# A change to a kernel

A Trainium2 kernel in Tile for eight cores. Each change is traced through the code before it is run; then its result is given, and at the end why.

## The inputs

From the reference program:

~~~python
kernel_name = 'mk_prb_d2_jaxref_r4_7aa8d6'
~~~

The reference program's inputs, by name, type and shape, before any split over the cores:

~~~text
L0_attn_x: bfloat16 [2, 2048, 256]
L0_attn_w_qkv: bfloat16 [256, 768]
L0_attn_w_out: bfloat16 [256, 256]
L0_ffn_w1: bfloat16 [1024, 256]
L0_ffn_b1: bfloat16 [1024]
L0_ffn_w2: bfloat16 [256, 1024]
L0_ffn_b2: bfloat16 [256]
L1_attn_time_mix_k: bfloat16 [256]
L1_attn_time_mix_v: bfloat16 [256]
L1_attn_time_mix_r: bfloat16 [256]
L1_attn_W_k: bfloat16 [256, 256]
L1_attn_W_v: bfloat16 [256, 256]
L1_attn_W_r: bfloat16 [256, 256]
L1_attn_W_o: bfloat16 [256, 256]
L1_attn_time_decay: bfloat16 [256]
L1_attn_time_first: bfloat16 [256]
L1_ffn_router: bfloat16 [256, 8]
L1_ffn_experts_gate: bfloat16 [8, 256, 128]
L1_ffn_experts_up: bfloat16 [8, 256, 128]
L1_ffn_experts_down: bfloat16 [8, 128, 256]
L1_ffn_shared_gate: bfloat16 [256, 256]
L1_ffn_shared_up: bfloat16 [256, 256]
L1_ffn_shared_down: bfloat16 [256, 256]
~~~

## The kernel

This version passes the check below. Parts that the changes do not touch are left out, as marked.

~~~python
import numpy as np
import ml_dtypes
import concourse.bass as bass
import concourse.tile as tile
from concourse import mybir
F32 = mybir.dt.float32
BF = mybir.dt.bfloat16
I32 = mybir.dt.int32
ALU = mybir.AluOpType
ACTF = mybir.ActivationFunctionType
P = 128
NCH = 4
CH = 512
BLK = 128
HB = BLK + 1
SL = 130
GROUPS = [list(range(8))]
NEG = -1.0e30
ONES = float(np.array([1.0, 1.0], ml_dtypes.bfloat16).view(np.float32)[0])
def input_shard_spec():
    return {"L0_attn_x": ("core_a", None, None)}
def _tables():
    T, D = 2048, 16
    inv = 1.0 / (10000.0 ** (np.arange(0, D, 2, dtype=np.float32) / np.float32(D)))
    fr = np.outer(np.arange(T, dtype=np.float32), inv.astype(np.float32)).astype(np.float32)
    cos, sin = np.cos(fr).T, np.sin(fr).T
    c16 = np.repeat(cos, 2, axis=0)
    s16 = np.repeat(sin, 2, axis=0).copy()
    s16[0::2] *= -1.0
    tq = np.tile(np.concatenate([c16, s16], 0), (4, 1))
    tc_ = np.tile(c16, (8, 1))
    ts_ = np.tile(s16, (8, 1))
    return [np.ascontiguousarray(a).astype(ml_dtypes.bfloat16) for a in (tq, tc_, ts_)]
class CountedPE:
    def __init__(self, eng):
        self.eng, self.cols = eng, 0.0
    def matmul(self, out, lhsT, rhs, **kw):
        part = lhsT.partition_size() / 128.0 if out.partition_size() > 32 else 0.25
        self.cols += part * out.free_size()
        return self.eng.matmul(out, lhsT=lhsT, rhs=rhs, **kw)
    def transpose(self, out, src, ident):
        self.cols += out.free_size()
        return self.eng.transpose(out, src, ident)
def kernel(tc, ins, outs):
    nc = tc.nc
    out = outs[0]
    V, S, G, SY = nc.vector, nc.scalar, nc.gpsimd, nc.sync
    PE = CountedPE(nc.tensor)
# ... lines 49 to 62 left out
    with ctx:
        cp = ctx.enter_context(tc.sbuf_pool(name="const", bufs=1))
        wk = ctx.enter_context(tc.sbuf_pool(name="work", bufs=2))
        pp = ctx.enter_context(tc.sbuf_pool(name="probs", bufs=5))
        ps_s = ctx.enter_context(tc.psum_pool(name="ps_s", bufs=2))
        ps_pv = ctx.enter_context(tc.psum_pool(name="ps_pv", bufs=1))
        ps_mm = ctx.enter_context(tc.psum_pool(name="ps_mm", bufs=3))
        def mm_tile():
            return ps_mm.tile([P, 512], F32, name="mm")
        def tr_tile():
            t = ps_mm.tile([P, 1024], BF, name="trp", tag="mm")
            return t
        ET = mybir.EngineType
        ctx.enter_context(tc.manual_schedule(engines={ET.PE, ET.Activation, ET.DVE, ET.Pool, ET.SP}))
        def after(inst, dep):
            tc.add_manual_dep(inst.ins if hasattr(inst, "ins") else inst, (dep.ins if hasattr(dep, "ins") else dep).name,
                              mybir.DependencyInfo(mybir.DependencyClass.Sync, mybir.DependencyReason.DATA), reason="order")
        xo = cp.tile([P, 4, 256], BF, name="xo")
        for c in range(4):
            (SY if c == 0 else G).dma_start(out=xo[:, c, :], in_=x[bass.ds(j * BLK + CH * c, BLK), :])
        cst = cp.tile([P, 3 * P], BF, name="cst")
        SY.dma_start(out=cst[:], in_=cst_d[:, :])
        ident, causal, onesm = cst[:, 0:P], cst[:, P:2 * P], cst[:, 2 * P:3 * P]
        wqkv = ins["L0_attn_w_qkv"]
        wraw = cp.tile([P, 2, 3, 64], BF, name="wraw")
        for s in range(3):
            S.dma_start(out=wraw[:, :, s, :], in_=wqkv.rearrange("(k p) c -> p k c", p=P)[:, :, bass.ds(j * 64 + 256 * s, 64)])
        tq = cp.tile([P, 2048], BF, name="tq")
        tcos = cp.tile([P, 2048], BF, name="tcos")
        tsin = cp.tile([P, 2048], BF, name="tsin")
        def rope_load(c):
            for d, t in ((tq_d, tq), (tc_d, tcos), (ts_d, tsin)):
                SY.dma_start(out=t[:, CH * c:CH * (c + 1)], in_=d[:, CH * c:CH * (c + 1)])
        rope_load(0)
        w1n = cp.tile([P, 8, 256], BF, name="w1n")
        def mid_loads(dep):
            after(SY.dma_start(out=w1n[:], in_=ins["L0_ffn_w1"].rearrange("(n p) d -> p n d", p=P)), dep)
            rope_load(1)
        w2n = cp.tile([P, 2, 1024], BF, name="w2n")
        xh = cp.tile([4, 256], BF, name="xh")
        hm = cp.tile([P, 4], F32, name="hm")
        vecb = cp.tile([P, 24], BF, name="vecb")
        vec = cp.tile([P, 24], F32, name="vec")
        wn = cp.tile([P, 4, 2, 256], BF, name="wn")
        wout = cp.tile([P, 4, 256], BF, name="wout")
        gate = cp.tile([P, 2, 8, P], BF, name="gate")
        up = cp.tile([P, 2, 8, P], BF, name="up")
        down = cp.tile([P, 8, 256], BF, name="down")
        sgu = cp.tile([P, 2, 2, 256], BF, name="sgu")
        sdown = cp.tile([P, 2, 256], BF, name="sdown")
        rout = cp.tile([P, 2, 8], BF, name="rout")
        rout32 = cp.tile([P, 2, 8], F32, name="rout32")
# ... lines 115 to 117 left out
        def mid2_loads(dep):
# ... lines 119 to 123 left out
            for i, n in enumerate(("W_k", "W_v", "W_r", "W_o")):
                SY.dma_start(out=wn[:, i, :, :], in_=ins["L1_attn_" + n].rearrange("(n p) d -> p n d", p=P))
            SY.dma_start(out=xh[0:1, :], in_=x[bass.ds((j * BLK + 2047) % 2048, 1), :])
            for c in range(1, 4):
                SY.dma_start(out=xh[c:c + 1, :], in_=x[bass.ds(j * BLK + (CH * c - 1), 1), :])
            for hh in range(4):
                SY.dma_start(out=wout[32 * hh:32 * hh + 16, :, :],
                             in_=ins["L0_attn_w_out"].rearrange("(g r) c -> r g c", r=64)[16 * hh:16 * hh + 16, :, :])
            rope_load(2)
        def late_loads(dep):
            after(SY.dma_start(out=hm[:], in_=hm_d[bass.ds(pid, 1), :, :].rearrange("a p f -> (a p) f")), dep)
            SY.dma_start(out=rout[:], in_=ins["L1_ffn_router"].rearrange("(k p) e -> p k e", p=P))
            for t, n in ((gate, "experts_gate"), (up, "experts_up")):
                for k in range(2):
                    SY.dma_start(out=t[:, k, :, :], in_=ins["L1_ffn_" + n][:, k * P:(k + 1) * P, :].rearrange("e p d -> p e d"))
            SY.dma_start(out=down[:], in_=ins["L1_ffn_experts_down"].rearrange("e p d -> p e d"))
            for i, n in enumerate(("shared_gate", "shared_up")):
                SY.dma_start(out=sgu[:, i, :, :], in_=ins["L1_ffn_" + n].rearrange("(k p) d -> p k d", p=P))
            SY.dma_start(out=sdown[:], in_=ins["L1_ffn_shared_down"].rearrange("(k p) d -> p k d", p=P))
            rope_load(3)
        def rsqrt(vin, shape, pool, nm):
            y = pool.tile(shape, F32, name=nm + "y")
            V.tensor_scalar(y[:], vin, 1e-5, None, op0=ALU.add)
            G.tensor_tensor(y[:], y[:], neg_half[:], op=ALU.pow)
            return y
        wqk = cp.tile([P, 2, 3, 4, 32], BF, name="wqk")
        def wqk_prep():
            for k in range(2):
                q4 = wraw[:, k, 0, :].rearrange("p (h d) -> p h d", d=16)
                k4 = wraw[:, k, 1, :].rearrange("p (h d) -> p h d", d=16)
                for dst, lo, src, sw in ((0, 0, q4, 0), (0, 16, q4, 1), (1, 0, k4, 0), (1, 16, k4, 0), (2, 0, k4, 1), (2, 16, k4, 1)):
                    o = wqk[:, k, dst, :, lo:lo + 16]
                    if sw:
                        G.tensor_copy(o[:, :, 0:16:2], src[:, :, 1:16:2])
                        V.tensor_copy(o[:, :, 1:16:2], src[:, :, 0:16:2])
                    else:
                        (V if lo == 0 else G).tensor_copy(o, src)
        qT = cp.tile([P, 2048], BF, name="qT")
        kTz = [cp.tile([P, 2048], BF, name=f"kT{i}") for i in range(2)]
        half_mask = cp.tile([P, 2], F32, name="half_mask")
        head_ones = cp.tile([P, 4], BF, name="head_ones")
        head_mask = cp.tile([P, 4], F32, name="head_mask")
        nrm = cp.tile([P, 4], F32, name="nrm")
        obuf = cp.tile([P, 3 * CH], BF, name="obuf")
        vv = cp.tile([P, 16, 4, 32], BF, name="vv")
        xs = [cp.tile([P, 2, P], BF, name=f"xs{c}") for c in range(4)]
        xg = [cp.tile([P, 8, 2, P], BF, name=f"xg{c}") for c in range(4)]
        xlast = cp.tile([P, 40, 2], BF, name="xlast")
        eps = cp.tile([P, 1], F32, name="eps")
        V.memset(eps[:], 1e-5)
        neg_half = cp.tile([P, 2], F32, name="neg_half")
        V.memset(neg_half[:], -0.5)
        def ownln(c0, c1, between=None):
            n_ = c1 - c0
            st = wk.tile([P, n_, 6], F32, name=f"st{c0}", bufs=1)
            mv = wk.tile([P, n_, 2], F32, name=f"mv{c0}", bufs=1)
# ... lines 180 to 183 left out
            rs = wk.tile([P, n_], F32, name=f"rs{c0}", bufs=1)
            S.activation(rs[:], mv[:, :, 1], ACTF.Sqrt, bias=eps[:])
            if between is not None:
                between()
            V.reciprocal(rs[:], rs[:])
            xn = wk.tile([P, n_, 256], BF, name=f"xn{c0}", bufs=1)
            for n in range(n_):
                V.tensor_scalar(xn[:, n, :], xo[:, c0 + n, :], mv[:, n, 0:1], rs[:, n:n + 1], op0=ALU.subtract, op1=ALU.mult)
            for n in range(n_):
                tp = tr_tile()
                for m in range(2):
                    PE.transpose(tp[:, m * P:(m + 1) * P], xn[:, n, m * P:(m + 1) * P], ident)
                last = S.copy(xs[c0 + n][:], tp[:, 0:256].rearrange("p (m t) -> p m t", m=2))
            return last
        def xgather(c):
            with tc.collective(replica_groups=GROUPS, shared_outs=[xg[c][:]], sems=1) as cc:
                (sem,) = cc.sems
                inc = cc.remote_dma_broadcast_einops(xg[c][:], xs[c][:], remote_sem=sem, repeat="R p k t -> S p R k t")
                cc.wait_inc(sem, inc, acquire=[xg[c][:]])
        def xlast_copy(c):
            return G.tensor_copy(xlast[:, 8 + 8 * c:16 + 8 * c, :], xg[c][:, :, :, P - 1])
        def prep(c):
            tcols = slice(CH * c, CH * (c + 1))
            def xr(k):
                return xg[c][:, bass.ds(grp * 4, 4), k, :]
            def proj(w):
                pt = mm_tile()
                for k in range(2):
                    PE.matmul(pt[:], lhsT=wqk[:, k, w, :, :].rearrange("p h d -> p (h d)"), rhs=xr(k), start=(k == 0), stop=(k == 1))
                return pt
            V.tensor_tensor(qT[:, tcols], proj(0)[:], tq[:, tcols], op=ALU.mult)
            yield 1
            ka = wk.tile([P, CH], BF, name="ka", bufs=1)
            V.tensor_tensor(ka[:], proj(1)[:], tcos[:, tcols], op=ALU.mult)
            yield 1
            kb = wk.tile([P, CH], BF, name="kb", bufs=1)
            V.tensor_tensor(kb[:], proj(2)[:], tsin[:, tcols], op=ALU.mult)
            V.tensor_tensor(ka[:], ka[:], kb[:], op=ALU.add)
            for i in range(2):
                V.tensor_scalar(kTz[i][:, tcols], ka[:], half_mask[:, i:i + 1], None, op0=ALU.mult)
            yield 1
            pv = mm_tile()
            for n in range(4):
                for k in range(2):
                    PE.matmul(pv[:, n * 64:(n + 1) * 64], lhsT=xg[c][:, bass.ds(grp * 4 + n, 1), k, :].rearrange("p a t -> p (a t)"), rhs=wraw[:, k, 2, :],
                              start=(k == 0), stop=(k == 1))
            V.tensor_copy(vv[:, 4 * c:4 * c + 4, :, 0:16], pv[:, 0:256].rearrange("p (n h d) -> p n h d", n=4, h=4))
            yield 1
            sqq = wk.tile([P, 2, CH], BF, name="sqq")
            G.tensor_tensor(sqq[:, 0, :], qT[:, tcols], qT[:, tcols], op=ALU.mult)
            G.tensor_tensor(sqq[:, 1, :], ka[:], ka[:], op=ALU.mult)
            yield 4
            pv = mm_tile()
            for i in range(2):
                for n in range(4):
                    PE.matmul(pv[:, 16 * i + 4 * n:16 * i + 4 * n + 4], lhsT=sqq[:, i, n * P:(n + 1) * P], rhs=head_ones[:],
                              start=True, stop=True, skip_group_check=True)
            V.tensor_reduce(nrm[:, c:c + 1], pv[:, 0:32], axis=mybir.AxisListType.X, op=ALU.max)
            yield 1
        osend = [cp.tile([P, 8, SL], BF, name=f"osend{i}") for i in range(2)]
        ohalo = cp.tile([P, 1], BF, name="ohalo")
        V.memset(ohalo[:], 0.0)
        recvs = [cp.tile([P, 8, SL], BF, name=f"recv{i}") for i in range(3)]
        pvts = {}
        def qk(c, kb, hp):
            r = kb - 4 * c
            qs = 128 * r if r > 0 else 0
            n = 512 - qs
            sc = ps_s.tile([P, 2, 512], F32, name="sc")
            for h2 in range(2):
                rows = slice(64 * h2, 64 * h2 + 64)
                PE.matmul(sc[:, h2, 0:n], lhsT=kTz[hp][rows, kb * P:(kb + 1) * P],
                          rhs=qT[rows, CH * c + qs:CH * (c + 1)], start=True, stop=(r < 0), skip_group_check=True)
            if r >= 0:
                for h2 in range(2):
                    PE.matmul(sc[:, h2, 0:P], lhsT=ident, rhs=causal, start=False, stop=True, skip_group_check=True)
            pr = pp.tile([P, 2, 512], BF, name="pr")
            S.activation(pr[:, :, 0:n], sc[:, :, 0:n], ACTF.Exp, scale=0.25)
            return pr
        def pv_mm(c, kb, prs):
            r = kb - 4 * c
            qs = 128 * r if r > 0 else 0
            n = 512 - qs
            if kb == 0:
                pvts[c] = ps_pv.tile([P, 512], F32, name="pvt")
            pvt = pvts[c]
            for hp in range(2):
                for h2 in range(2):
                    h = hp + 2 * h2
                    PE.matmul(pvt[32 * h:32 * h + 32, qs:512], lhsT=vv[:, kb, h, :], rhs=prs[hp][:, h2, 0:n],
                              start=(kb == 0), stop=(kb == 4 * c + 3), skip_group_check=True)
        safe = {}
        def normalise(pvt, dst):
            ot = wk.tile([P, 16, 32], F32, name="ot", bufs=1)
            V.transpose(ot[:].rearrange("p b r -> p (b r)"), pvt[:])
            rc = wk.tile([P, 16], F32, name="rc")
            V.reciprocal(rc[:], ot[:, :, 16])
            yield 1
            V.tensor_tensor(on[:, :, 0:16], ot[:, :, 0:16], rc[:].unsqueeze(2).to_broadcast([P, 16, 16]), op=ALU.mult)
            V.transpose(dst, on[:].rearrange("p b r -> p (b r)"))
        def norm(c):
            slot = 2 * CH * (c % 2)
            yield from normalise(pvts[c], obuf[:, slot:slot + CH])
            yield 1
            os_ = osend[c % 2]
            own = os_[:, bass.ds(grp * 4, 4), :]
            off = safe[c // 2] * -CH + slot if c % 2 else slot
            ob = obuf[:, bass.ds(off, CH)] if c % 2 else obuf[:, slot:slot + CH]
            V.tensor_copy(own[:, :, 1:HB], ob.rearrange("p (s t) -> p s t", s=4))
            E = S.copy if c == 3 else V.tensor_copy
            E(own[:, 1:4, 0:1], ob.rearrange("p (s t) -> p s t", s=4)[:, 0:3, P - 1:P])
            E(own[:, 0:1, 0:1], ohalo[:].unsqueeze(1))
            if c < 3:
                V.tensor_copy(ohalo[:], obuf[:, bass.ds(off + 511, 1)] if c % 2 else obuf[:, slot + 511:slot + 512])
            rv = recvs[c % 3]
            with tc.collective(replica_groups=GROUPS, shared_outs=[rv[:]], sems=1) as cc:
                (sem,) = cc.sems
                inc = cc.remote_dma_broadcast_einops(rv[:], os_[:], remote_sem=sem, rearrange="R p S t -> S p R t")
                cc.wait_inc(sem, inc, acquire=[rv[:]])
            yield 1
        def guard_flag(pair):
            ind = wk.tile([P, 1], BF, name="ind")
            mx = wk.tile([P, 1], F32, name="gmx")
            V.tensor_reduce(mx[:], nrm[:, 0:2 * pair + 2], axis=mybir.AxisListType.X, op=ALU.max)
            V.tensor_scalar(ind[:], mx[:], 240.0, None, op0=ALU.is_gt)
            pt = mm_tile()
            PE.matmul(pt[0:1, 0:1], lhsT=ind[:], rhs=head_sum[:], start=True, stop=True)
            fl = wk.tile([1, 1], I32, name="fl")
            V.tensor_scalar(fl[:], pt[0:1, 0:1], 1.0, None, op0=ALU.min)
            safe[pair] = fl
        def safe_attention(pair):
            pr = xg[0][:].rearrange("p a k t -> p (a k) t")
            prT = xg[1][:].rearrange("p a k t -> p (a k) t")
            qm = prT[:, 4:8, :]
            blk = lambda b: bass.ds(b * P, P)
            with tc.For_i(0, 8) as i:
                g = i + 8 * pair
                def scores(kb, diag):
                    t = ps_s.tile([P, 2, 512], F32, name="sc")
                    for h in range(4):
                        PE.matmul(t[:, 0, h * P:(h + 1) * P], lhsT=qm[:, h, :], rhs=kTz[h % 2][:, blk(kb)],
                                  start=True, stop=not diag, skip_group_check=True)
                        if diag:
                            PE.matmul(t[:, 0, h * P:(h + 1) * P], lhsT=causal, rhs=ident, start=False, stop=True, skip_group_check=True)
                    return t[:, 0, :].rearrange("p (h k) -> p h k", h=4)
                for h in range(4):
                    V.tensor_scalar(qm[:, h, :], qT[:, blk(g)], head_mask[:, h:h + 1], None, op0=ALU.mult)
                m = wk.tile([P, 4], F32, name="rowmax")
                V.tensor_reduce(m[:], scores(g, True), axis=mybir.AxisListType.X, op=ALU.max)
                with tc.For_i(0, g) as kb:
                    m2 = wk.tile([P, 4], F32, name="rowmax2")
                    V.tensor_reduce(m2[:], scores(kb, False), axis=mybir.AxisListType.X, op=ALU.max)
                    V.tensor_tensor(m[:], m[:], m2[:], op=ALU.max)
                V.tensor_scalar(m[:], m[:], -0.25, None, op0=ALU.mult)
                po = ps_pv.tile([P, 512], F32, name="pvt") if pair else mm_tile()
                PE.matmul(po[:, 0:P], lhsT=wz[:, 0:P], rhs=wz[:, 0:P], start=True, stop=False, skip_group_check=True)
                def block(kb, diag):
                    t = scores(kb, diag)
                    for h in range(4):
                        S.activation(pr[:, h, :], t[:, h, :], ACTF.Exp, scale=0.25, bias=m[:, h:h + 1])
                    tp = ps_s.tile([P, 2, 1024], BF, name="trs", tag="sc")
                    for h in range(4):
                        PE.transpose(tp[:, 0, h * P:(h + 1) * P], pr[:, h, :], ident)
                    V.tensor_copy(prT[:, 0:4, :].rearrange("p h t -> p (h t)"), tp[:, 0, 0:512])
                    vb = prT[:, 8, :].rearrange("p (h d) -> p h d", h=4)
                    V.tensor_copy(vb, vv[:, bass.ds(kb, 1), :, :].rearrange("p a h d -> p (a h) d"))
                    for h in range(4):
                        PE.matmul(po[32 * h:32 * h + 32, 0:P], lhsT=vb[:, h, :], rhs=prT[:, h, :],
                                  start=False, stop=diag, skip_group_check=True)
                with tc.For_i(0, g) as kb:
                    block(kb, False)
                block(g, True)
                ot = wk.tile([P, 16, 32], F32, name="ot", bufs=1)
                V.transpose(ot[:, 0:4, :].rearrange("p b r -> p (b r)"), po[:, 0:P])
                rc = wk.tile([P, 16], F32, name="rc")
                V.reciprocal(rc[:, 0:4], ot[:, 0:4, 16])
                V.tensor_tensor(on[:, 0:4, 0:16], ot[:, 0:4, 0:16], rc[:, 0:4].unsqueeze(2).to_broadcast([P, 4, 16]), op=ALU.mult)
                V.transpose(obuf[:, blk(i)], on[:, 0:4, :].rearrange("p b r -> p (b r)"))
        def guard(pair):
            safe[pair] = nc.values_load(safe[pair][0:1, 0:1], engines=[ET.PE, ET.Activation, ET.DVE, ET.Pool, ET.SP], min_val=0, max_val=1)
            with tc.If(safe[pair] > 0, preferred_fallthrough_block=True):
                safe_attention(pair)
        w1T = cp.tile([P, 2, 1024], BF, name="w1T")
        w2T = cp.tile([P, 8, 256], BF, name="w2T")
        hg = wk.tile([P, 8, 2, 2 * HB], BF, name="hg", bufs=1)
        al1 = cp.tile([P, 8], F32, name="al1")
        wAB = cp.tile([P, 3, 2, 2, 256], BF, name="wAB")
        woT = cp.tile([P, 2, 256], BF, name="woT")
        woc = cp.tile([P, 4, 256], BF, name="woc")
        fb = cp.tile([P, 2, 4, HB], F32, name="fb")
        fbc = cp.tile([P, 2, 4, HB], F32, name="fbc")
        wdec_rep = cp.tile([P, 2, P], F32, name="wdec_rep")
        w128 = cp.tile([P, 2, 4], F32, name="w128")
        wcum = cp.tile([P, 2, P], F32, name="wcum")
        uwc = cp.tile([P, 8], F32, name="uwc")
        on = cp.tile([P, 16, 32], BF, name="on")
        tree = fbc[:].rearrange("p n c t -> p (n c t)")
        sg2 = fb[:].rearrange("p n c t -> p (n c t)").bitcast(BF)[:, 0:2048].rearrange("p (n d) -> p n d", n=2)
        al2 = cp.tile([P, 2], F32, name="al2")
        om = cp.tile([P, 6], F32, name="om")
        rsum = cp.tile([P, 4], F32, name="rsum")
        fbb = cp.tile([P, 2, 4, HB], BF, name="fbb")
        def memsets():
# ... lines 387 to 396 left out
            for i in range(2):
                for h in range(4):
                    G.memset(half_mask[32 * h:32 * h + 32, i:i + 1], float(h % 2 == i))
            G.memset(on[:, :, 16:32], 0.0)
        def memsets2():
            dep = G.memset(zz[:], 0.0)
            G.memset(pcar[:], NEG)
            G.memset(qcar[:], 0.0)
            for i in range(2):
                G.memset(qls[i][:, :, 0:1], 0.0)
                G.memset(qas[i][:, :, 0:1], 1.0)
            return dep
        sg1 = hg[:].rearrange("p m h t -> p (m h t)")[:, 0:2048].rearrange("p (n d) -> p n d", n=8)
        def abs_mean(dst, w, sign, n, size):
            G.tensor_tensor(w[:], w[:], sign, op=ALU.mult)
            yield 1
            half = size // 2
            t = tree[:, 0:n * half].rearrange("p (n d) -> p n d", n=n)
            G.tensor_tensor(t, w[:, :, 0:half], w[:, :, half:size], op=ALU.add)
            yield 1
            while half > 1:
                half //= 2
                G.tensor_tensor(t[:, :, 0:half], t[:, :, 0:half], t[:, :, half:2 * half], op=ALU.add)
            G.tensor_scalar(dst[:].unsqueeze(2), t[:, :, 0:1], 1.0 / size, None, op0=ALU.mult)
        def wprep():
            for m in range(2):
                tp = tr_tile()
                for n in range(8):
                    PE.transpose(tp[:, n * P:(n + 1) * P], sg1[:, n, m * P:(m + 1) * P], ident)
                V.tensor_copy(w1T[:, m, :], tp[:])
                yield 1
            for n in range(2):
                S.activation(sg2[:, n, :], w2n[:, n, :], ACTF.Sign)
                yield 1
            for n in range(2):
                tp = tr_tile()
                for kk in range(8):
                    PE.transpose(tp[:, kk * P:(kk + 1) * P], sg2[:, n, kk * P:(kk + 1) * P], ident)
# ... lines 435 to 461 left out
        ident32 = cp.tile([P, P], F32, name="ident32")
        def consts2():
            G.tensor_copy(ident32[:], ident)
            G.tensor_copy(rout32[:], rout[:])
            G.tensor_scalar(sdown[:], sdown[:], 0.5, None, op0=ALU.mult)
        def consts():
            G.tensor_copy(vec[:, 0:20], vecb[:, 0:20])
            for m in range(2):
                G.tensor_scalar(wdec_rep[:, m, :], zz[:], wdec[:, m:m + 1], None, op0=ALU.add)
            G.tensor_scalar(w128[:], wdec_rep[:, :, 0:4], 128.0, None, op0=ALU.mult)
            uw = wk.tile([P, 2], F32, name="uw", bufs=1)
            G.tensor_tensor(uw[:], wdec, ufirst, op=ALU.add)
            G.tensor_scalar(uwc[:, 0:2], uw[:], 30.0, None, op0=ALU.add)
            G.tensor_scalar(uwc[:, 2:4], uw[:], -30.0, None, op0=ALU.add)
            G.tensor_scalar(uwc[:, 4:6], uw[:], -0.5, None, op0=ALU.mult)
            G.tensor_scalar(uwc[:, 6:8], wdec, -1.0, None, op0=ALU.mult)
            G.tensor_scalar(om[:], vec[:, 10:16], -1.0, 1.0, op0=ALU.mult, op1=ALU.add)
# ... lines 479 to 491 left out
        xno = wk.tile([P, 2, 4, HB], BF, name="xno", bufs=1)
        xoT = wk.tile([P, 2, 4, HB], BF, name="xoT", bufs=1)
        def ffn_hidden(m):
            if True:
                ph = ps_s.tile([P, 2, 512], F32, name="sc")
                for half in range(2):
                    for k in range(2):
                        PE.matmul(ph[:, half, 0:2 * HB], lhsT=w1T[:, k, m * P:(m + 1) * P],
                                  rhs=xno[:, k, 2 * half:2 * half + 2, :].rearrange("p c t -> p (c t)"), start=(k == 0), stop=(k == 1))
                S.activation(hg[:, m, :, :], ph[:, :, 0:2 * HB], ACTF.Gelu, bias=b1[:, m:m + 1], scale=al1[:, m:m + 1])
        def ffn_out():
            for half in range(2):
                for n in range(2):
                    pf = mm_tile()
                    for k in range(8):
                        PE.matmul(pf[:, 0:2 * HB], lhsT=w2T[:, k, n * P:(n + 1) * P], rhs=hg[:, k, half, :], start=(k == 0), stop=(k == 7))
# ... lines 508 to 511 left out
                    yield 1
                pm = mm_tile()
                for n in range(2):
                    PE.matmul(pm[:, 0:2 * HB], lhsT=onesm, rhs=fbb[:, n, 2 * half:2 * half + 2, :].rearrange("p c t -> p (c t)"), start=(n == 0), stop=(n == 1))
# ... lines 516 to 520 left out
        pcar = cp.tile([P, 2, 1], F32, name="pcar")
        qcar = cp.tile([P, 2, 1], F32, name="qcar")
        zz = cp.tile([P, P], F32, name="zz")
        qls = [cp.tile([P, 2, P + 1], F32, name=f"ql{i}") for i in range(2)]
        qas = [cp.tile([P, 2, P + 1], F32, name=f"qa{i}") for i in range(2)]
        def exchange(src, shape, nm):
            dst = wk.tile([P, 8] + shape, F32, name=nm)
            with tc.collective(replica_groups=GROUPS, shared_outs=[dst[:]], sems=1) as cc:
                (sem,) = cc.sems
                inc = cc.remote_dma_broadcast_einops(dst[:], src[:], remote_sem=sem, repeat="R p f -> S p R f")
                cc.wait_inc(sem, inc, acquire=[dst[:]])
            return dst
        def piece(c):
            rv = recvs[c % 3]
            ql, qa = qls[c % 2], qas[c % 2]
            def mm_tile():
                return ps_mm.tile([P, 512], F32, name="mm")[:]
            own = [rv[:, bass.ds(grp * 4 + r, 1), :].rearrange("p a t -> p (a t)") for r in range(4)]
            pa = mm_tile()
            for n in range(2):
                for r in range(4):
                    PE.matmul(pa[:, n * 256:n * 256 + HB], lhsT=woc[:, r, n * P:(n + 1) * P], rhs=own[r][:, 0:HB], start=(r == 0), stop=(r == 3))
            xc = wk.tile([P, 2, HB], F32, name="xc")
            V.tensor_tensor(xc[:], pa.rearrange("p (n t) -> p n t", n=2)[:, :, 0:HB], fbc[:, :, c, :], op=ALU.add)
            sq = wk.tile([P, 2, HB], BF, name="sq")
            V.tensor_tensor(sq[:], xc[:], xc[:], op=ALU.mult)
            yield 2
            pvr = mm_tile()
            for n in range(2):
                PE.matmul(pvr[:, 0:1], lhsT=sq[:, n, 1:HB], rhs=onesm[:, 0:1], start=(n == 0), stop=(n == 1))
            for n in range(2):
                PE.matmul(pvr[:, 1:2], lhsT=sq[:, n, 0:1].to_broadcast([P, P]), rhs=onesm[:, 0:1], start=(n == 0), stop=(n == 1))
            rs = rsqrt(pvr[:, 0:2], [P, 2], wk, "l1")
            rsh = wk.tile([P, 2], BF, name="rsh")
            G.tensor_copy(rsh[:, 0:1], rs[:, 0:1])
            G.tensor_tensor(rsh[:, 1:2], rs[:, 0:1], rsh[:, 0:1], op=ALU.subtract)
            yield 3
            prs = mm_tile()
            for i in range(2):
                PE.matmul(prs[:, 0:P], lhsT=rsh[:, i:i + 1].to_broadcast([P, P]), rhs=ident, start=(i == 0), stop=(i == 1))
            rsb = prs[:, 0:P].unsqueeze(1).to_broadcast([P, 2, P])
            xb = wk.tile([P, 2, HB], BF, name="xn1b")
            V.tensor_tensor(xb[:, :, 1:HB], xc[:, :, 1:HB], rsb, op=ALU.mult)
            if c == 0:
                V.tensor_scalar(xb[:, :, 0], xc[:, :, 0], rs[:, 1:2], hm[:, 0:1], op0=ALU.mult, op1=ALU.mult)
            else:
                V.tensor_scalar(xb[:, :, 0], xc[:, :, 0], rs[:, 1:2], None, op0=ALU.mult)
            xnf = wk.tile([P, 2, P], F32, name="xn1f")
            V.tensor_tensor(xnf[:], xc[:, :, 1:HB], rsb, op=ALU.mult)
            yield 2
            pkv = mm_tile()
            for i in range(3):
                if i == 2:
                    pr3 = mm_tile()
                for e in range(2):
                    o = pr3[:, e * P:(e + 1) * P] if i == 2 else pkv[:, (2 * i + e) * P:(2 * i + e + 1) * P]
                    first = True
                    for m in range(2):
                        for ab in range(2):
                            PE.matmul(o, lhsT=wAB[:, i, ab, m, e * P:(e + 1) * P],
                                      rhs=xb[:, m, (1 - ab):(1 - ab) + P], start=first, stop=(m == 1 and ab == 1))
                            first = False
                if i == 0:
                    yield 1
                if i == 1:
                    kv = wk.tile([P, 2, 2, P], F32, name="kv")
                    V.tensor_copy(kv[:].rearrange("p a e t -> p (a e t)"), pkv)
                    kk, v_ = kv[:, 0], kv[:, 1]
                    pl = wk.tile([P, 2, P + 1], F32, name="pl")
                    for m in range(2):
                        V.tensor_tensor_scan(pl[:, m, 1:], wdec_rep[:, m, :], kk[:, m, :], NEG, op0=ALU.add, op1=ALU.max)
                    pe_ = wk.tile([P, 2], F32, name="pend")
                    V.tensor_copy(pe_[:], pl[:, :, P])
                    pall = exchange(pe_, [2], "pall")
                    yield 1, "P"
            for m in range(2):
                PE.matmul(pr3[:, 256:264], lhsT=xnf[:, m, :], rhs=rout32[:, m, :], start=(m == 0), stop=(m == 1))
            rt = wk.tile([P, 2, P], F32, name="rt")
            S.activation(rt[:], pr3[:, 0:256].rearrange("p (e t) -> p e t", e=2), ACTF.Tanh, scale=0.5)
            lg = wk.tile([P, 8], F32, name="lg")
            V.tensor_copy(lg[:], pr3[:, 256:264])
            kw = wk.tile([P, 2, P], F32, name="kw", bufs=1)
            for m in range(2):
                V.tensor_scalar(kw[:, m, :], kk[:, m, :], uwc[:, 6 + m:7 + m], None, op0=ALU.add)
            acts = wk.tile([P, 10, P], BF, name="acts")
            def gu(g, which):
                units = list(range(4 * g, min(4 * g + 4, 10)))
                pt = mm_tile()
                for ui, u in enumerate(units):
                    for k in range(2):
                        lt = (gate, up)[which][:, k, u, :] if u < 8 else sgu[:, which, k, (u - 8) * P:(u - 7) * P]
                        PE.matmul(pt[:, ui * P:(ui + 1) * P], lhsT=lt, rhs=xb[:, k, 1:HB], start=(k == 0), stop=(k == 1))
                return pt
            def gate_act(g, pg):
                w = 512 if g < 2 else 256
                th = wk.tile([P, 512], BF, name="th")
                S.activation(th[:, 0:w], pg[:, 0:w], ACTF.Tanh, scale=0.5)
                s1 = wk.tile([P, 512], BF, name="s1")
                V.scalar_tensor_tensor(s1[:, 0:w], th[:, 0:w], 1.0, pg[:, 0:w], op0=ALU.add, op1=ALU.mult)
                return s1
            def up_act(g, s1, pu):
                w = 512 if g < 2 else 256
                units = list(range(4 * g, min(4 * g + 4, 10)))
                V.tensor_tensor(acts[:, units[0]:units[0] + len(units), :].rearrange("p e t -> p (e t)"), s1[:, 0:w], pu[:, 0:w], op=ALU.mult)
            yield 1
            t8 = wk.tile([P, 8], F32, name="t8")
            V.max(t8[:], lg[:])
            nm = wk.tile([P, 1], F32, name="nm")
            V.tensor_scalar(nm[:], t8[:, 0:1], -1.0, None, op0=ALU.mult)
            pg = gu(0, 0)
            yield 1
            ex = wk.tile([P, 8], F32, name="ex")
            sm = wk.tile([P, 1], F32, name="sm")
            S.activation(ex[:], lg[:], ACTF.Exp, bias=nm[:], accum_out=sm[:])
            s1 = gate_act(0, pg)
            pu = gu(0, 1)
            yield 1
            chain = wk.tile([P, 2, 5], F32, name="pchain")
            V.tensor_copy(chain[:, :, 0:1], pcar[:])
            for m in range(2):
                V.tensor_tensor_scan(chain[:, m, 1:5], w128[:, m, :], pall[:, bass.ds(grp * 4, 4), m], chain[:, m, 0:1], op0=ALU.add, op1=ALU.max)
            V.tensor_copy(pl[:, :, 0:1], chain[:, :, bass.ds(j, 1)])
            for m in range(2):
                V.scalar_tensor_tensor(pl[:, m, 1:P], wcum[:, m, 0:P - 1], pl[:, m, 0:1], pl[:, m, 1:P], op0=ALU.add, op1=ALU.max)
            d2 = wk.tile([P, 2, P], F32, name="d2", bufs=1)
            V.tensor_tensor(d2[:], pl[:, :, 0:P], kw[:], op=ALU.subtract)
            ee = wk.tile([P, 3, 2, P], F32, name="ee")
# ... lines 648 to 654 left out
            yield 2
            S.activation(ee[:, 0], ee[:, 0], ACTF.Exp)
            S.activation(ee[:, 1], ee[:, 1], ACTF.Exp, scale=-1.0)
            for m in range(2):
                S.activation(th1[:, m, :], th1[:, m, :], ACTF.Tanh, scale=0.5, bias=uwc[:, 4 + m:5 + m])
            up_act(0, s1, pu)
            pg = gu(1, 0)
            yield 2, "S"
            snv = wk.tile([P, 2, P], F32, name="snv", bufs=1)
# ... lines 664 to 667 left out
            qe = wk.tile([P, 4], F32, name="qe")
# ... lines 669 to 676 left out
            gg = wk.tile([P, 2, P], F32, name="gg")
# ... lines 678 to 686 left out
            cf = wk.tile([P, 8], F32, name="cf")
            V.scalar_tensor_tensor(cf[:], lg[:], t8[:, 1:2], ex[:], op0=ALU.is_ge, op1=ALU.mult)
            cfb = wk.tile([P, 8], BF, name="cfb")
            V.tensor_scalar(cfb[:], cf[:], sm[:], 0.5, op0=ALU.mult, op1=ALU.mult)
            hh = wk.tile([P, 2, P], F32, name="hh")
# ... lines 692 to 705 left out
            qch = wk.tile([P, 2, 5], F32, name="qch")
# ... lines 707 to 710 left out
            qi = wk.tile([P, 2, 1], F32, name="qi")
            V.tensor_copy(qi[:], qch[:, :, bass.ds(j, 1)])
            y = wk.tile([P, 2, P], BF, name="y")
# ... lines 714 to 733 left out
            fo = wk.tile([P, 256], BF, name="fo")
            V.tensor_copy(fo[:], po[:, 0:256])
            fall = wk.tile([P, 8, 256], BF, name="fall", bufs=1)
# ... lines 737 to 744 left out
        def busy(n, t):
            for _ in range(n):
                PE.matmul(t[:, 256:512], lhsT=wz[:, 0:P], rhs=wz[:, 0:256], start=True, stop=True, skip_group_check=True)
        def tail_piece(po):
# ... lines 749 to 751 left out
            t1 = ps_s.tile([P, 2, 512], F32, name="sc")
            t2 = ps_s.tile([P, 2, 512], F32, name="sc")
            pl = wk.tile([P, 2, P + 1], F32, name="pl")
            G.memset(pl[:, :, 0:1], NEG)
            chain = wk.tile([P, 2, 5], F32, name="pchain")
            qch = wk.tile([P, 2, 5], F32, name="qch")
# ... lines 758 to 761 left out
            xc = wk.tile([P, 2, HB], F32, name="xc")
            sq = wk.tile([P, 2, HB], BF, name="sq")
# ... lines 764 to 781 left out
            xb = wk.tile([P, 2, HB], BF, name="xn1b")
            V.tensor_scalar(xb[:, :, 0], xc[:, :, 0], rs[:, 1:2], None, op0=ALU.mult)
            lg = wk.tile([P, 8], F32, name="lg")
# ... lines 785 to 787 left out
            def project(i, o):
                for e in range(2):
                    for m in range(2):
                        for ab in range(2):
                            PE.matmul(o[:, e * P:(e + 1) * P], lhsT=wAB[:, i, ab, m, e * P:(e + 1) * P], rhs=xb[:, m, (1 - ab):(1 - ab) + P],
                                      start=(m == 0 and ab == 0), stop=(m == 1 and ab == 1), skip_group_check=True)
            kp, vp = t1[:, 1, 0:256], t2[:, 1, 0:256]
            project(0, kp)
            v_ = wk.tile([P, 2, 2, P], F32, name="kv")[:, 0]
# ... lines 797 to 799 left out
            t8 = wk.tile([P, 8], F32, name="t8")
            V.max(t8[:], lg[:])
            pe_ = wk.tile([P, 2], F32, name="pend")
# ... lines 803 to 807 left out
            rt = wk.tile([P, 2, P], F32, name="rt")
            S.activation(rt[:], t2[:, 0, 0:256].rearrange("p (e t) -> p e t", e=2), ACTF.Tanh, scale=0.5)
            nm = wk.tile([P, 1], F32, name="nm")
            V.tensor_scalar(nm[:], t8[:, 0:1], -1.0, None, op0=ALU.mult)
            ex = wk.tile([P, 8], F32, name="ex")
            sm = wk.tile([P, 1], F32, name="sm")
            S.activation(ex[:], lg[:], ACTF.Exp, bias=nm[:], accum_out=sm[:])
            ka_ = wk.tile([P, 2, P], F32, name="kw", bufs=1)
            V.tensor_tensor(ka_[:], wcum[:], kk, op=ALU.subtract)
            kb_ = wk.tile([P, 2, P], F32, name="snv", bufs=1)
# ... lines 818 to 824 left out
            acts = wk.tile([P, 10, P], BF, name="acts")
            flat = lambda t, g: t.rearrange("p e t -> p (e t)")[:, 512 * g:min(512 * g + 512, 1280)]
            def gu(g, which, pt):
                units = list(range(4 * g, min(4 * g + 4, 10)))
                for ui, u in enumerate(units):
                    for k in range(2):
                        lt = (gate, up)[which][:, k, u, :] if u < 8 else sgu[:, which, k, (u - 8) * P:(u - 7) * P]
                        PE.matmul(pt[:, ui * P:(ui + 1) * P], lhsT=lt, rhs=xb[:, k, 1:HB], start=(k == 0), stop=(k == 1), skip_group_check=True)
            def gu_tanh(g, pg):
                S.activation(flat(th, g), pg, ACTF.Tanh, scale=0.5)
            def gu_copy(g, pg, pu):
                S.copy(flat(gb, g), pg)
                S.copy(flat(ub, g), pu)
            t3 = ps_s.tile([P, 2, 512], F32, name="sc")
# ... lines 839 to 849 left out
            cf = wk.tile([P, 8], F32, name="cf")
# ... lines 851 to 853 left out
            cfb = wk.tile([P, 8], BF, name="cfb")
# ... lines 855 to 860 left out
            pin = wk.tile([P, 2, 1], F32, name="pin", bufs=1)
            V.tensor_copy(pin[:], chain[:, :, bass.ds(j, 1)])
            d2 = wk.tile([P, 2, P], F32, name="d2", bufs=1)
            for m in range(2):
                V.scalar_tensor_tensor(d2[:, m, :], ka_[:, m, :], pin[:, m, :], kb_[:, m, :], op0=ALU.add, op1=ALU.max)
            ee = wk.tile([P, 3, 2, P], F32, name="ee")
# ... lines 867 to 879 left out
            qe = wk.tile([P, 4], F32, name="qe")
# ... lines 881 to 890 left out
            t4 = ps_s.tile([P, 2, 512], F32, name="sc")
# ... lines 892 to 903 left out
            gg = wk.tile([P, 2, P], F32, name="gg")
            hh = wk.tile([P, 2, P], F32, name="hh")
# ... lines 906 to 926 left out
            qi = wk.tile([P, 2, 1], F32, name="qi")
            V.tensor_copy(qi[:], qch[:, :, bass.ds(j, 1)])
            y = wk.tile([P, 2, P], BF, name="y")
# ... lines 930 to 933 left out
            fo = wk.tile([P, 256], BF, name="fo")
            V.tensor_copy(fo[:], po[:, 0:256])
            fall = wk.tile([P, 8, 256], BF, name="fall", bufs=1)
# ... lines 937 to 942 left out
        def run(*gens):
            for g in gens:
                for _ in g:
                    pass
        head_sum = cp.tile([P, 1], BF, name="head_sum")
        V.memset(head_sum[:], 1.0)
        wz = cp.tile([P, 512], BF, name="wz")
        V.memset(wz[:], 0.0)
        pwz = ps_pv.tile([P, 512], F32, name="pvt")
        def warm(n):
            for _ in range(n):
                PE.matmul(pwz[:], lhsT=wz[:, 0:P], rhs=wz[:], start=True, stop=True, skip_group_check=True)
# ... lines 955 to 967 left out
        HALF = 1.0
# ... lines 969 to 973 left out
        class Filler:
            def __init__(self, gen, chunk=None, after=None):
                self.gen, self.chunk, self.at, self.need, self.done, self.after = gen, chunk, clock[0], None, False, after
                self.n = 0
            def ready(self):
                if self.after is not None:
                    if not self.after.done:
                        return False
                    self.after, self.at = None, clock[0] + 3.0
                if self.at > clock[0] + 1e-6:
                    return False
                if self.chunk is not None and self.chunk >= 2 and "E" not in marks[self.chunk - 2]:
                    return False
                return self.need is None or self.chunk == 0 or self.need in marks[self.chunk - 1]
            def step(self):
                try:
                    d = next(self.gen)
                    self.n += 1
                    d, self.need = d if isinstance(d, tuple) else (d, None)
                    self.at = clock[0] + d
                except StopIteration:
                    self.done = True
                    if self in active:
                        active.remove(self)
        def add(gen, chunk=None, after=None, front=False):
            f = Filler(gen, chunk, after)
            active.insert(0, f) if front else active.append(f)
            return f
        def pump(n=1):
            got = 0
            while got < n:
                for f in active:
                    if f.ready():
                        f.step()
                        if not f.done:
                            got += 1
                        break
                else:
                    return got
            return got
        def drain(fillers, upto=99):
            for f in fillers:
                while not f.done and f.n < (upto if f not in (w2,) else 99):
                    f.step()
        def keep_busy():
            PE.cols = min(PE.cols - 850, 300)
            while PE.cols < -100.0:
                n = min(512, int(-PE.cols) // 64 * 64 + 64)
                PE.matmul(ps_mm.tile([P, 512], F32, name="mm")[:, 0:n], lhsT=wz[:, 0:P], rhs=wz[:, 0:n], start=True, stop=True, skip_group_check=True)
        prev = None
        for c in range(4):
# ... lines 1025 to 1036 left out
            elif c == 2:
                p3 = add(prep(3))
                must = [p3]
            else:
                must = []
            for kb in range(4 * c + 4):
                if (c, kb) == (1, 2):
                    drain([pf, p1])
                    guard_flag(0)
                if (c, kb) == (2, 2):
                    consts2()
                if (c, kb) == (2, 10):
                    drain([p2, p3])
                    guard_flag(1)
                if (c, kb) == (1, 4):
                    drain([fal, fi, fw])
                    fa2 = add(abs_mean(al2, w2n, sg2, 2, 1024))
                    guard(0)
                    active.insert(0, nf)
                    for m in range(8):
                        ffn_hidden(m)
# ... lines 1058 to 1061 left out
                    pcs.append(add(piece(0), 0, fo_))
                prs = [qk(c, kb, 0)]
                clock[0] += HALF
                pump(1)
                keep_busy()
                prs.append(qk(c, kb, 1))
                if prev is not None:
                    pv_mm(*prev)
                    if prev[0] != c:
                        if c == 1:
                            xgather(2)
                            xgather(3)
                        nf = add(norm(c - 1), front=True)
                        nf.step()
                        if c == 1:
                            nf.step()
                            active.remove(nf)
                        if c == 3:
                            nf.step()
                            guard(1)
                        if c >= 2:
                            pcs.append(add(piece(c - 1), c - 1, nf))
                if (c, kb) == (1, 1):
                    for i in range(4):
                        dep = xlast_copy(i)
                    late_loads(dep)
                prev = (c, kb, prs)
                clock[0] += HALF
                pump(2)
# ... lines 1091 to 1094 left out
        po3 = ps_pv.tile([P, 512], F32, name="pvt")
# ... lines 1096 to 1106 left out
~~~

## The check

Each version is built for the chip and then run in the instruction-level simulator with its race detector on. The run must end, and the outputs must be finite and agree with the reference within bounds. A version can fail by a data race, a semaphore race, a deadlock, NaN or inf, wrong values, a read of memory that it has not written, or a refusal by the build. The simulator fills memory that was never written with NaN and refuses most reads of bytes that still belong to an earlier tile. Tile gives a tile its slot at its first write; tiles of one tag take their slots in the order in which the code first writes them, while other ready work may be reordered; a deadlock over slots is found when the kernel is built.

## Change 1, to the kernel above

~~~diff
--- before.py
+++ after.py
@@ -164,7 +164,7 @@
         head_ones = cp.tile([P, 4], BF, name="head_ones")
         head_mask = cp.tile([P, 4], F32, name="head_mask")
         nrm = cp.tile([P, 4], F32, name="nrm")
-        obuf = cp.tile([P, 3 * CH], BF, name="obuf")
+        obuf = cp.tile([P, 4 * CH], BF, name="obuf")
         vv = cp.tile([P, 16, 4, 32], BF, name="vv")
         xs = [cp.tile([P, 2, P], BF, name=f"xs{c}") for c in range(4)]
         xg = [cp.tile([P, 8, 2, P], BF, name=f"xg{c}") for c in range(4)]
@@ -282,19 +282,19 @@
             V.tensor_tensor(on[:, :, 0:16], ot[:, :, 0:16], rc[:].unsqueeze(2).to_broadcast([P, 16, 16]), op=ALU.mult)
             V.transpose(dst, on[:].rearrange("p b r -> p (b r)"))
         def norm(c):
-            slot = 2 * CH * (c % 2)
+            slot = 3 * CH * (c % 2)
             yield from normalise(pvts[c], obuf[:, slot:slot + CH])
             yield 1
             os_ = osend[c % 2]
             own = os_[:, bass.ds(grp * 4, 4), :]
-            off = safe[c // 2] * -CH + slot if c % 2 else slot
-            ob = obuf[:, bass.ds(off, CH)] if c % 2 else obuf[:, slot:slot + CH]
+            off = safe[c // 2] * (-CH if c % 2 else CH) + slot
+            ob = obuf[:, bass.ds(off, CH)]
             V.tensor_copy(own[:, :, 1:HB], ob.rearrange("p (s t) -> p s t", s=4))
             E = S.copy if c == 3 else V.tensor_copy
             E(own[:, 1:4, 0:1], ob.rearrange("p (s t) -> p s t", s=4)[:, 0:3, P - 1:P])
             E(own[:, 0:1, 0:1], ohalo[:].unsqueeze(1))
             if c < 3:
-                V.tensor_copy(ohalo[:], obuf[:, bass.ds(off + 511, 1)] if c % 2 else obuf[:, slot + 511:slot + 512])
+                V.tensor_copy(ohalo[:], obuf[:, bass.ds(off + 511, 1)])
             rv = recvs[c % 3]
             with tc.collective(replica_groups=GROUPS, shared_outs=[rv[:]], sems=1) as cc:
                 (sem,) = cc.sems
@@ -319,13 +319,13 @@
             with tc.For_i(0, 8) as i:
                 g = i + 8 * pair
                 def scores(kb, diag):
-                    t = ps_s.tile([P, 2, 512], F32, name="sc")
+                    t = mm_tile()
                     for h in range(4):
-                        PE.matmul(t[:, 0, h * P:(h + 1) * P], lhsT=qm[:, h, :], rhs=kTz[h % 2][:, blk(kb)],
+                        PE.matmul(t[:, h * P:(h + 1) * P], lhsT=qm[:, h, :], rhs=kTz[h % 2][:, blk(kb)],
                                   start=True, stop=not diag, skip_group_check=True)
                         if diag:
-                            PE.matmul(t[:, 0, h * P:(h + 1) * P], lhsT=causal, rhs=ident, start=False, stop=True, skip_group_check=True)
-                    return t[:, 0, :].rearrange("p (h k) -> p h k", h=4)
+                            PE.matmul(t[:, h * P:(h + 1) * P], lhsT=causal, rhs=ident, start=False, stop=True, skip_group_check=True)
+                    return t[:].rearrange("p (h k) -> p h k", h=4)
                 for h in range(4):
                     V.tensor_scalar(qm[:, h, :], qT[:, blk(g)], head_mask[:, h:h + 1], None, op0=ALU.mult)
                 m = wk.tile([P, 4], F32, name="rowmax")
@@ -341,10 +341,10 @@
                     t = scores(kb, diag)
                     for h in range(4):
                         S.activation(pr[:, h, :], t[:, h, :], ACTF.Exp, scale=0.25, bias=m[:, h:h + 1])
-                    tp = ps_s.tile([P, 2, 1024], BF, name="trs", tag="sc")
+                    tp = tr_tile()
                     for h in range(4):
-                        PE.transpose(tp[:, 0, h * P:(h + 1) * P], pr[:, h, :], ident)
-                    V.tensor_copy(prT[:, 0:4, :].rearrange("p h t -> p (h t)"), tp[:, 0, 0:512])
+                        PE.transpose(tp[:, h * P:(h + 1) * P], pr[:, h, :], ident)
+                    V.tensor_copy(prT[:, 0:4, :].rearrange("p h t -> p (h t)"), tp[:, 0:512])
                     vb = prT[:, 8, :].rearrange("p (h d) -> p h d", h=4)
                     V.tensor_copy(vb, vv[:, bass.ds(kb, 1), :, :].rearrange("p a h d -> p (a h) d"))
                     for h in range(4):
@@ -353,12 +353,12 @@
                 with tc.For_i(0, g) as kb:
                     block(kb, False)
                 block(g, True)
-                ot = wk.tile([P, 16, 32], F32, name="ot", bufs=1)
-                V.transpose(ot[:, 0:4, :].rearrange("p b r -> p (b r)"), po[:, 0:P])
-                rc = wk.tile([P, 16], F32, name="rc")
-                V.reciprocal(rc[:, 0:4], ot[:, 0:4, 16])
-                V.tensor_tensor(on[:, 0:4, 0:16], ot[:, 0:4, 0:16], rc[:, 0:4].unsqueeze(2).to_broadcast([P, 4, 16]), op=ALU.mult)
-                V.transpose(obuf[:, blk(i)], on[:, 0:4, :].rearrange("p b r -> p (b r)"))
+                ot = prT[:, 9:11, :].rearrange("p a t -> p (a t)").bitcast(F32).rearrange("p (b r) -> p b r", r=32)
+                rc = prT[:, 11, :].bitcast(F32)[:, 0:4]
+                V.transpose(ot.rearrange("p b r -> p (b r)"), po[:, 0:P])
+                V.reciprocal(rc, ot[:, :, 16])
+                V.tensor_tensor(on[:, 0:4, 0:16], ot[:, :, 0:16], rc.unsqueeze(2).to_broadcast([P, 4, 16]), op=ALU.mult)
+                V.transpose(obuf[:, bass.ds(i * P + CH, P)], on[:, 0:4, :].rearrange("p b r -> p (b r)"))
         def guard(pair):
             safe[pair] = nc.values_load(safe[pair][0:1, 0:1], engines=[ET.PE, ET.Activation, ET.DVE, ET.Pool, ET.SP], min_val=0, max_val=1)
             with tc.If(safe[pair] > 0, preferred_fallthrough_block=True):
@@ -565,8 +565,6 @@
                 V.tensor_scalar(xb[:, :, 0], xc[:, :, 0], rs[:, 1:2], hm[:, 0:1], op0=ALU.mult, op1=ALU.mult)
             else:
                 V.tensor_scalar(xb[:, :, 0], xc[:, :, 0], rs[:, 1:2], None, op0=ALU.mult)
-            xnf = wk.tile([P, 2, P], F32, name="xn1f")
-            V.tensor_tensor(xnf[:], xc[:, :, 1:HB], rsb, op=ALU.mult)
             yield 2
             pkv = mm_tile()
             for i in range(3):
@@ -594,11 +592,11 @@
                     pall = exchange(pe_, [2], "pall")
                     yield 1, "P"
             for m in range(2):
-                PE.matmul(pr3[:, 256:264], lhsT=xnf[:, m, :], rhs=rout32[:, m, :], start=(m == 0), stop=(m == 1))
+                PE.matmul(pr3[:, 256:264], lhsT=xc[:, m, 1:HB], rhs=rout32[:, m, :], start=(m == 0), stop=(m == 1))
             rt = wk.tile([P, 2, P], F32, name="rt")
             S.activation(rt[:], pr3[:, 0:256].rearrange("p (e t) -> p e t", e=2), ACTF.Tanh, scale=0.5)
             lg = wk.tile([P, 8], F32, name="lg")
-            V.tensor_copy(lg[:], pr3[:, 256:264])
+            V.tensor_scalar(lg[:], pr3[:, 256:264], rs[:, 0:1], None, op0=ALU.mult)
             kw = wk.tile([P, 2, P], F32, name="kw", bufs=1)
             for m in range(2):
                 V.tensor_scalar(kw[:, m, :], kk[:, m, :], uwc[:, 6 + m:7 + m], None, op0=ALU.add)
@@ -1077,7 +1075,6 @@
                             nf.step()
                             active.remove(nf)
                         if c == 3:
-                            nf.step()
                             guard(1)
                         if c >= 2:
                             pcs.append(add(piece(c - 1), c - 1, nf))
~~~

### Trace

1. The diff, hunk by hunk.
 - `obuf` grows from 1536 to 2048 BF columns.
 - `norm`: the odd slot moves from 1024 to 1536. `off` becomes a register expression for even chunks too, so `ob` and the `ohalo` source are dynamic.
 - `scores`: its tile moves from tag `sc` (`ps_s`, 2 bufs) to tag `mm` (`ps_mm`, 3 bufs).
 - `block`: `tp` moves from tag `sc` to `tr_tile()`, tag `mm`.
 - End of `safe_attention`: `ot` and `rc` become views of `prT` (`xg[1]`), rows 9–10 and 11. Blocks land at `i * P + CH`.
 - `piece`: `xnf` and its multiply go. The router matmul reads `xc`, and `lg` is scaled by `rs[:, 0:1]`.
 - Main loop, c == 3: one `nf.step()` before `guard(1)` goes.

2. `obuf` arithmetic. Normal results are at 0..511 (even) and 1536..2047 (odd). Safe blocks i = 0, 3, 7 start at 512, 896 and 1408, so they fill 512..1535: even chunk 512..1023, odd chunk 1024..1535. Even `off` is 0 or 512; odd `off` is 1536 or 1024. The largest column read is 1536 + 511 = 2047, inside the tile. With flag 0 every read falls on columns that `normalise` wrote; with flag 1, on columns the `If` body wrote.

3. Is `safe[c // 2]` a register value, not the tile `fl`, when `off` is built? For c = 0, two steps run at (1,0): the first stops at the yield inside `normalise`, the second at the `yield 1` before `os_`. Then `active.remove(nf)`; the filler returns only by `active.insert(0, nf)`, after `guard(0)` has executed `safe[pair] = nc.values_load(...)`. For c = 2, the one step stops inside `normalise`, `guard(1)` follows with no pump between, and `off` is built two steps later. Chunk 1 comes after `guard(0)`, and chunk 3 after `guard(1)`. The value is loaded for DVE and Activation, the engines that use it.

4. The removed step. Earlier, the ordinary result had to be in `obuf[:, 0:512]` before the guard overwrote it. Now the second half of norm(2) writes 0..511 after the guard, while the guard writes 512..1535. Could the late write destroy a safe result? The ranges are disjoint, so no.

5. What stays live across `guard(1)`: `ot` (one buffer) and `rc` of norm(2). The old safe body took a new `ot` of the same tag, which would have needed the slot that norm(2) still held. The new body uses `ot = prT[:, 9:11, :]...` and takes neither tag. `on` is shared, but norm(2) writes `on[:, :, 0:16]` before its second transpose reads it, and that follows the guard in code order on V. Columns 16:32 stay zero from `memsets`.
 The pair-1 `po` takes the single `pvt` buffer: chunk 2's `pvt` was last read by `V.transpose(ot..., pvt[:])` in the first step, and `pvts[3]` is created only by `pv_mm` with kb == 0, one iteration later. The slot is free.

6. The views. Rows 9..10 give 256 BF = 512 bytes = 128 F32 = 4 × 32, at byte 9·256 = 2304, a multiple of 4. Row 11 gives 64 F32, four used, at byte 2816. `prT` rows 0:4, 4:8 and 8 hold the transposed probabilities, `qm` and `vb`, so nothing overlaps. `V.transpose` writes all 128 values of `ot` before `V.reciprocal(rc, ot[:, :, 16])`. The other readers of the gathered data in `xg[1]` are prep(1), drained at (1,2), and `xlast_copy`, issued at (1,1), both before `guard(0)`. The interior of `ffn_in` is partly left out; no verdict is drawn from it.

7. PSUM slots, pair 0. `po`, `t` and `tp` each need one `mm` slot, three at most. `t` is released once the four `Exp` have read it, and `tp` is first written by transposes of `pr`, which come after those `Exp`. Hence `po` plus one slot is enough. At (1,4) `fal`, `fi` and `fw` are drained, and printed `prep` and `wprep` consume each `mm` tile before they yield.
 Pair 1: `po` is in `ps_pv`, so one free `mm` slot suffices. Can fillers hold all three? At (3,0) only piece(0) and piece(1) exist; piece(2) is added after `guard(1)`. In the printed parts a piece carries one tile over a yield: `pkv` at i == 0, then `pg`, then `pu`. `pkv` is copied to `kv` before the "P" yield, and `pr3` is read by `rt` and `lg` before the next yield. Two holders leave one slot. Piece lines 664–733 are partly unseen and not guessed at.

8. Banks and bits. `t` is 512 F32 = 2048 bytes, one bank. For each h the causal matmul with `start=False` follows its own `start=True`, so the next head's clear, which by the Trainium skill's PSUM page covers the whole bank, reaches only finished columns whose data stays. `po` is in another bank. `tp` has 512 unit-step BF elements, pairs that fill aligned words.

9. Router algebra. `pvr[:, 0:1]` is `sq[:, n, 1:HB]` transposed times `onesm[:, 0:1]`, so its partition is the token, and `rs[:, 0:1]` is that token's factor. The matmul with `lhsT=xc[:, m, 1:HB]` puts tokens on output partitions. Is scaling afterwards the same? The factor does not depend on the feature, so it leaves the sum. The old `rsb` rebuilt `rs` from two BF parts, so only rounding differs. The bias `nm`, `t8`, `ex` and `cf` all use the scaled `lg`.
 Legality: `lg` has one PSUM tensor input and a `[P, 1]` F32 scalar. `xc` starts at a 4-byte multiple. Both matmul operands are F32, as `xnf` was.

10. Lifetimes. `xc` and `l1y` (two buffers by the pool default) are now read until `lg`. Could piece(2) wait for a slot of piece(0) that is not yet released in code order? `ready()` demands "E" in `marks[0]` for chunk 2. No printed line of `piece` up to `lg` changes `marks`, and the `P` yield itself precedes `lg`, so the visible code places no mark before the last read. The tail has its own `xc` after those pieces' earlier reads.
 The wait that vanishes with `xnf` ordered PE after V's multiply; the new matmul depends on `xc` written by V, an edge that Tile tracks.

11. Space: `obuf` adds 1024 bytes per partition, and the removed `xn1f` freed 2 × 1024 unless an unseen tail line keeps the tag. Growth is at most 1 KiB.

12. Weighing. No fault was found. The riskiest new access is the dynamic read of `obuf` for even chunks; it is closed by `off = safe[c // 2] * (-CH if c % 2 else CH) + slot` together with the write at `i * P + CH`. The remaining risk is an `mm` slot shortage at `guard(1)` from unseen piece lines. The forecast is that the version passes.

Verdict before the run: it passes the check (chance of passing: 85 in 100).

### Result

The version deadlocked.

~~~text
concourse.bass_interp.DeadlockException: Deadlock detected!
Tile mm_1700 (needed by I-1682, BassTileConditionalBlock from kernel.py::364) is waiting for a slot of tag 'mm' (without tag= or offset=, a tile's tag is its name) of pool 'ps_mm' (bufs=3); only 1 of that tag's slots is held (by mm_1648), but this control-flow block can't start until as many are free as its body uses.
If the tiles on a line above must be live at the same time, raise bufs= for their tag or give some of them another tag.
Core 0, ins I-1803, InstTensorTensor from kernel.py::282 deadlocked waiting for instruction I-1801, InstTensorTensor from kernel.py::360 to complete in instruction I-1803
Core 0, ins I-1803, InstTensorTensor from kernel.py::282 deadlocked waiting for instruction I-1802, InstStreamTranspose from kernel.py::361 to complete in instruction I-1803
Core 0, ins I-1803, InstTensorTensor from kernel.py::282 deadlocked waiting for instruction I-1682, BassTileConditionalBlock from kernel.py::364 to start in instruction I-1803
Core 0, ins I-1804, InstStreamTranspose from kernel.py::283 deadlocked waiting for instruction I-1801, InstTensorTensor from kernel.py::360 to complete in instruction I-1804
Core 0, ins I-1804, InstStreamTranspose from kernel.py::283 deadlocked waiting for instruction I-1803, InstTensorTensor from kernel.py::282 to complete in instruction I-1804
Core 0, ins I-1805, InstMatmult from kernel.py::40 deadlocked waiting for instruction I-1682, BassTileConditionalBlock from kernel.py::364 to start in instruction I-1805
Core 0, ins I-1806, InstMatmult from kernel.py::40 deadlocked waiting for instruction I-1805, InstMatmult from kernel.py::40 to start in instruction I-1806
Core 0, ins I-1807, InstMatmult from kernel.py::40 deadlocked waiting for instruction I-1806, InstMatmult from kernel.py::40 to start in instruction I-1807
Core 0, ins I-1810, InstMatmult from kernels/kernel
~~~

## Trying a fix

The message says that the block of line 364, I-1682, may start only with as many `mm` slots free as its body uses. One of three is held, by mm_1648, so the body counts for three. It is `guard(1)`: I-1803 and I-1804, behind it, are the second half of norm(2). Step 7 asked only for `po` plus one live tile. The change put four `scores` tiles and two `tp` tiles on `mm`, while a piece carries one `mm` tile over a yield (likely mm_1648); its later readers stand behind the block in manual order. The listing is cut. The body must need at most two `mm` slots. Returning only `scores` to `sc` leaves two `tp` tiles; `sc` is held by nobody at either guard. `guard(0)` adds `po`, three again, but no filler active there carries an `mm` tile over a yield.

~~~diff
--- before.py
+++ after.py
@@ -320,11 +320,11 @@
                 g = i + 8 * pair
                 def scores(kb, diag):
-                    t = mm_tile()
+                    t = ps_s.tile([P, 2, 512], F32, name="sc")
                     for h in range(4):
-                        PE.matmul(t[:, h * P:(h + 1) * P], lhsT=qm[:, h, :], rhs=kTz[h % 2][:, blk(kb)],
+                        PE.matmul(t[:, 0, h * P:(h + 1) * P], lhsT=qm[:, h, :], rhs=kTz[h % 2][:, blk(kb)],
                                   start=True, stop=not diag, skip_group_check=True)
                         if diag:
-                            PE.matmul(t[:, h * P:(h + 1) * P], lhsT=causal, rhs=ident, start=False, stop=True, skip_group_check=True)
-                    return t[:].rearrange("p (h k) -> p h k", h=4)
+                            PE.matmul(t[:, 0, h * P:(h + 1) * P], lhsT=causal, rhs=ident, start=False, stop=True, skip_group_check=True)
+                    return t[:, 0, :].rearrange("p (h k) -> p h k", h=4)
                 for h in range(4):
                     V.tensor_scalar(qm[:, h, :], qT[:, blk(g)], head_mask[:, h:h + 1], None, op0=ALU.mult)
~~~

At `guard(1)` the body asks for at most two `mm` slots, and with mm_1648 held two are free. `sc` was used by this body before the change, and every `qk` tile there has been read by its `Exp`. PSUM stays at eight banks: four, one and three. The margin on `mm` is nil, and a later fault in the router change or the longer life of `xc` may have been hidden, but nothing printed points to one. A pass is likely. Chance of passing: 86 in 100.

The patched version passed the check.

The pass bears out that the body's demand on `mm` was the fault, but not that `mm_1648` belongs to a piece, nor that two `tp` tiles count as exactly two. For `guard(1)` step 7 asked for one `mm` slot alone, since `po` is in `ps_pv` there; `po` plus one was its count for pair 0. That `guard(0)` finds no holder rests partly on left-out lines. The patch cures the fault for the check (it was not run on a chip) and gives up the move of `scores` off `sc`. Returning `tp` as well would restore the margin.

## Why change 1 failed

The rule is in the message: a control-flow block "can't start until as many are free as its body uses". Tile schedules an `If` as one discrete unit, so the body cannot start with two slots and wait inside for a third.

Before the change these lines were protected by their tag. Both `scores` and `tp` used `sc`, whose tiles the printed `qk` and `ffn_hidden` read before returning, and pair 0's `po` was the body's only `mm` tile.

On a chip. The build stops while the instructions are being ordered, so no program exists and nothing reaches a chip.

The trace in hindsight. Step 7 went wrong. It said "one free `mm` slot suffices" and so took the one slot that two holders leave as enough, counting only tiles live together, as for straight-line code. That the body of `tc.If` could take slots one at a time while running was assumed without checking.

The print showed both halves: six `mm` calls in a pair-1 trip against three slots, and `pg = gu(0, 0)` followed by `yield 1` before `gate_act(0, pg)` in pieces that may still be active at `guard(1)`.

Step 12 named an `mm` shortage at `guard(1)` but blamed "unseen piece lines"; the printed carries sufficed to raise it. Step 7's pair-0 conclusion, that `po` plus one slot is enough, rests on the same wrong count: that trip writes seven `mm` calls, `po` included. The printed part of the message reports no shortage for pair 0, and the patched version, which keeps `po` and both `tp` calls on `mm` there, passed.

To carry over. When a change moves tiles inside a Tile `If` or loop onto another tag, compare the slots the whole body asks for, not its peak of live tiles, with those free at entry. Count as taken any tile that a generator carries over a `yield` and whose later readers stand behind the block in manual order. More calls than `bufs` are no fault in themselves: before the change the body wrote six tiles of tag `sc`, which has two slots, and the version passed.
